# A change to a kernel

A Trainium2 kernel in Tile for eight cores. Each change is traced through the code before it is run; then its result is given, and at the end why.

## The inputs

From the reference program:

~~~python
kernel_name = 'mk_adj_ffn_d1_adj_r2_2343b5'
~~~

The reference program's inputs, by name, type and shape, before any split over the cores:

~~~text
x: bfloat16 [2048, 512]
adj: bfloat16 [2048, 2048]
L0_gnn_W: bfloat16 [8, 512, 64]
L0_gnn_a1: bfloat16 [8, 64]
L0_gnn_a2: bfloat16 [8, 64]
L0_gnn_W1: bfloat16 [256, 512]
L0_gnn_b1: bfloat16 [256]
L0_gnn_W2: bfloat16 [128, 256]
L0_gnn_b2: bfloat16 [128]
L0_gnn_W3: bfloat16 [256, 128]
L0_gnn_b3: bfloat16 [256]
L0_gnn_W4: bfloat16 [512, 256]
L0_gnn_b4: bfloat16 [512]
L0_ffn_gate_W: bfloat16 [512, 8]
L0_ffn_gate_b: bfloat16 [8]
L0_ffn_expert_W: bfloat16 [8, 512, 512]
L0_ffn_expert_b: bfloat16 [8, 512]
~~~

## The kernel

This version passes the check below. Lines that stand in the diff are not repeated here, as marked.

~~~python
import numpy as np
import ml_dtypes
from concourse import mybir
from concourse.replica_groups import get_cc_xor_peer_info
BF = mybir.dt.bfloat16
F32 = mybir.dt.float32
ALU = mybir.AluOpType
AF = mybir.ActivationFunctionType
AX = mybir.AxisListType
ENG = mybir.EngineType
GROUPS = [list(range(8))]
N, F, H, D = 2048, 512, 8, 64
R = 256
def input_shard_spec():
    rows = ("core_a", "core_b", "hbm")
    return {"x": (rows, None), "adj": (rows, None)}
def kernel(tc, ins, outs):
    nc = tc.nc
    out = outs[0]
    with tc.sbuf_pool(name="sb", bufs=1) as sb:
        body(tc, nc, ins, out, sb)
NOSYNC = mybir.DependencyClass.NoSync
# ... lines 23 to 77 stand in the diff
    nc = tc.nc
    with tc.manual_schedule(), tc.sbuf_pool(name="sb", bufs=1) as sb:
        body(tc, nc, ins, outs[0], sb)
def body(tc, nc, ins, out, sb):
    with tc.sbuf_pool(name="fr", bufs=1) as fr:
        env = front(tc, nc, ins, sb, fr)
    rest(tc, nc, out, sb, env)
def front(tc, nc, ins, sb, fr):
    V, A, P, T = nc.vector, nc.scalar, nc.gpsimd, nc.tensor
    def load(name, shape, src, eng=None, dt=BF, pool=None):
# ... lines 88 to 115 stand in the diff
    V.memset(neg1[:], -1.0)
    ones1 = sb.tile([1, 128], BF, name="ones1")
    V.memset(ones1[:], 1.0)
    ones128 = sb.tile([128, 128], BF, name="ones128")
    V.memset(ones128[:], 1.0)
    ones512 = fr.tile([128, 512], BF, name="ones512")
    V.memset(ones512[:], 1.0)
    wpad = sb.tile([128, 2, 2, 128], BF, name="wpad")
# ... lines 124 to 131 stand in the diff
    rs = sb.tile([128, 2], F32, name="l1rs")
    xcT = sb.tile([128, 4, R], BF, name="xcT")
    adjT = sb.tile([128, 16, R], BF, name="adjT")
    W1T = sb.tile([128, 4, 256], BF, name="W1T")
    W2T = sb.tile([128, 2, 128], BF, name="W2T")
    W3T = sb.tile([128, 256], BF, name="W3T")
    W4T = sb.tile([128, 2, 512], BF, name="W4T")
    whb = fr.tile([128, 2, H, D], BF, name="whb")
    dsr = sb.tile([128, 2, 2, 8], F32, name="dsr")
    dss = sb.tile([128, 2, 2, 8], F32, name="dss")
    ed = sb.tile([128, 2, 8], F32, name="ed")
    edr = sb.tile([128, 2, 8], F32, name="edr")
    g = sb.tile([128, 16], F32, name="g")
    X = [sb.tile([128, H, D + 1], BF, name=f"X{t}") for t in range(2)]
    Xa = [sb.tile([128, 8, H, D + 1], BF, name=f"Xa{t}") for t in range(2)]
    ga = sb.tile([128, 8, 16], F32, name="ga")
    wz = sb.tile([128, 512], BF, name="wz")
    gT = sb.tile([128, 16, 128], BF, name="gT")
    wb = sb.tile([128, H, R], BF, name="wb")
    xb = sb.tile([128, 2, F], F32, name="xb")
# ... lines 152 to 169 stand in the diff
        for t in range(2):
            V.bn_stats(out=st[:, t], in_=x[:, t])
            V.bn_aggr(out=mv[:, t], in_=st[:, t])
            V.tensor_scalar(out=xc[:, t], in0=x[:, t], scalar1=mv[:, t, 0:1], scalar2=None, op0=ALU.subtract)
            tposes([xcv[:, t, :, k] for k in range(4)], xcT[:, :, t * 128:(t + 1) * 128], A.copy)
        V.tensor_scalar(out=rs[:], in0=mv[:, :, 1], scalar1=1e-5, scalar2=None, op0=ALU.add)
        P.tensor_tensor(out=rs[:], in0=rs[:], in1=hf[:, 0:2], op=ALU.pow)
        for t in range(2):
            m = ps.tile([128, H, D], F32, name="pm", bufs=4)
# ... lines 179 to 193 stand in the diff
                                                remote_sem=cc.sems[0], repeat="R p f -> S p R f")
            i1 = cc.remote_dma_broadcast_einops(Xa[1][:].rearrange("p r h d -> p r (h d)"), X[1][:].rearrange("p h d -> p (h d)"),
                                                remote_sem=cc.sems[2], repeat="R p f -> S p R f")
            trig = cc.last_trigger
            cc.wait_inc(cc.sems[1], ig, acquire=[ga[:]])
            cc.wait_inc(cc.sems[0], i0, acquire=[Xa[0][:]])
            cc.wait_inc(cc.sems[2], i1, acquire=[Xa[1][:]])
        eW = sb.tile([128, 8, 4, F], BF, name="eW")
# ... lines 202 to 246 stand in the diff
            T.matmul(po[it][:, b, c0:c1], lhsT, rhs, start=((it, b) not in started), stop=last, skip_group_check=True)
            started.add((it, b))
# ... lines 249 to 257 stand in the diff
                             func=AF.Relu, bias=neg1[:])
            elif what == "ts":
                M[j] = at.tile([128, H, R], BF, name="M", bufs=4)
                for h in range(H):
                    V.tensor_scalar(out=M[j][:, h], in0=wb[:, h], scalar1=ga[:, r, t * 8 + h:t * 8 + h + 1], scalar2=1.0,
                                    op0=ALU.mult, op1=ALU.max)
            elif what == "mask":
                PP[j] = at.tile([128, H, R], BF, name="P", bufs=5)
                (P if eng == "p" else V).tensor_tensor(out=PP[j][:], in0=M[j][:], in1=adjT[:, j].unsqueeze(1).broadcast_to([128, H, R]), op=ALU.mult)
            elif what == "E":
                for it in range(2):
                    for b in range(2):
                        acc(it, b, adjT[:, j, it * 128:(it + 1) * 128], Xa[t][:, r, 4 * b:4 * b + 4], 0, 260, False)
            elif what == "main":
                for it in range(2):
                    for h in range(H):
                        b = h // 4
# ... lines 275 to 293 stand in the diff
    h2 = sb.tile([128, R], BF, name="h2")
    h3 = sb.tile([128, 2, R], BF, name="h3")
    x1 = sb.tile([128, 2, F], F32, name="x1")
    xm = sb.tile([128, 2, F], BF, name="xm")
    xmv = xm[:].rearrange("p t (f k) -> p t f k", k=4)
    xmT = sb.tile([128, 4, R], BF, name="xmT")
    st2 = sb.tile([128, 2, 6], F32, name="l2st")
    mv2 = sb.tile([128, 2, 2], F32, name="l2mv")
    rs2 = sb.tile([128, 2], F32, name="l2rs")
    cb = sb.tile([128, 2, 8], F32, name="cb")
    cT = sb.tile([8, 2, 128], BF, name="cT")
# ... lines 305 to 324 stand in the diff
                T.matmul(pm[:, 0:128], W2T[:, k], h1[:, k, TS[t]], start=(k == 0), stop=(k == 1))
            A.activation(out=h2[:, TS[t]], in_=pm[:, 0:128], func=AF.Relu, bias=bcol[:, 2:3])
        def s_3(t):
# ... lines 328 to 450 stand in the diff
~~~

## The check

Each version is built for the chip and then run in the instruction-level simulator with its race detector on. The run must end, and the outputs must be finite and agree with the reference within bounds. A version can fail by a data race, a semaphore race, a deadlock, NaN or inf, wrong values, a read of memory that it has not written, or a refusal by the build. The simulator fills memory that was never written with NaN and refuses most reads of bytes that still belong to an earlier tile. Tile gives a tile its slot at its first write; tiles of one tag take their slots in the order in which the code first writes them, while other ready work may be reordered; a deadlock over slots is found when the kernel is built.

## Change 1, to the kernel above

~~~diff
--- before.py
+++ after.py
@@ -23,55 +23,42 @@
 SYNC = mybir.DependencyClass.Sync
 def after(tc, inst, dep, why):
     tc.add_manual_dep(inst.ins, dep.ins.name, mybir.DependencyInfo(SYNC, mybir.DependencyReason.DATA), reason=why)
-def plan(order):
-    ev = []
-    act = dve = pool = 0.6
-    queue = list(order)
-    z_free = 0.0
-    masks = []
-    done = {}
-    kind = {}
-    total = 22.0
+def plan(order, nb, npool):
+    ev, done, masks = [], {}, []
+    act, dve, pool = 0.0, 0.8, 1.5
+    queue, b, p = list(order), 0, 0
     while queue or masks:
-        if queue and act <= dve + 0.2 and len(masks) < 3:
+        due = sorted(m for m in masks if m[0] <= max(dve, act))
+        if due or not queue:
+            t, j = sorted(masks)[0]
+            masks.remove((t, j))
+            if p < npool and pool <= max(dve, t) + 1.0:
+                p += 1
+                st = max(pool, t + 0.1)
+                pool = st + 4.05
+                done[j] = pool
+                ev.append((st, "mask", j, "p"))
+            else:
+                st = max(dve, t + 0.1)
+                dve = st + 1.2
+                done[j] = dve
+                ev.append((st, "mask", j, "v"))
+        elif b < nb and act <= dve:
             j = queue.pop(0)
-            kind[j] = "B"
-            zt = max(z_free, act - 0.5)
-            ev.append((zt, "z", j, None))
-            st = max(act, zt + 0.6)
-            act = st + 1.85
-            z_free = act
-            ev.append((st, "relu", j, None))
-            ev.append((zt + 0.1, "E", j, None))
+            b += 1
+            ev.append((act, "z", j, None))
+            ev.append((act + 0.01, "E", j, None))
+            ev.append((act + 0.6, "relu", j, None))
+            act += 2.45
             masks.append((act, j))
-            continue
-        ready = [m for m in masks if m[0] <= max(dve, pool)] or (masks if not queue else [])
-        if ready and pool <= dve and pool + 4.2 < total and ready[0][0] <= pool + 1.0:
-            t, j = ready[0]
-            masks.remove(ready[0])
-            st = max(pool, t + 0.1)
-            pool = st + 4.1
-            ev.append((st, "mask", j, "p"))
-            done[j] = pool
-            continue
-        ready = [m for m in masks if m[0] <= dve] or (masks if not queue else [])
-        if ready:
-            t, j = ready[0]
-            masks.remove(ready[0])
-            st = max(dve, t + 0.1)
-            dve = st + 1.2
-            ev.append((st, "mask", j, "v"))
-            done[j] = dve
-            continue
-        if queue:
+        else:
             j = queue.pop(0)
-            kind[j] = "C"
             ev.append((dve, "ts", j, None))
             ev.append((dve + 1.6, "mask", j, "v"))
             dve += 2.8
             done[j] = dve
     for j, t in done.items():
-        ev.append((t + 0.15, "main", j, None))
+        ev.append((t + 0.2, "main", j, None))
     ev.sort(key=lambda e: e[0])
     return ev
 def kernel(tc, ins, outs):
@@ -88,28 +75,31 @@
         t = (pool or sb).tile(shape, dt, name=name)
         (eng or nc.sync).dma_start(out=t[:], in_=src)
         return t
-    x = load("x", [128, 2, F], ins["x"].rearrange("(t p) f -> p t f", p=128))
+    x = sb.tile([128, 2, F], BF, name="x")
+    nc.sync.dma_start(out=x[:, 0], in_=ins["x"][0:128])
+    nc.scalar.dma_start(out=x[:, 1], in_=ins["x"][128:256])
     W = load("W", [128, H, 4, D], ins["L0_gnn_W"].rearrange("h (p k) d -> p h k d", p=128), A, pool=fr)
     ident_d = nc.inline_tensor(np.eye(128).astype(ml_dtypes.bfloat16), name="ident_c")
     ident = load("ident", [128, 128], ident_d[:])
     a2 = load("a2", [128, H, D], ins["L0_gnn_a2"][:, :].unsqueeze(0).broadcast_to([128, H, D]), pool=fr)
     a1 = load("a1", [128, H, D], ins["L0_gnn_a1"][:, :].unsqueeze(0).broadcast_to([128, H, D]), pool=fr)
     adj = load("adj", [128, 2, N], ins["adj"].rearrange("(t p) j -> p t j", p=128), pool=fr)
-    W1 = load("W1", [128, 2, 512], ins["L0_gnn_W1"].rearrange("(t p) f -> p t f", p=128), pool=fr)
-    W2 = load("W2", [128, 256], ins["L0_gnn_W2"][:, :], pool=fr)
-    W3 = load("W3", [128, 2, 128], ins["L0_gnn_W3"].rearrange("(t p) f -> p t f", p=128), pool=fr)
-    W4 = load("W4", [128, 4, 256], ins["L0_gnn_W4"].rearrange("(t p) f -> p t f", p=128), pool=fr)
+    W1 = load("W1", [128, 2, 512], ins["L0_gnn_W1"].rearrange("(t p) f -> p t f", p=128))
+    W2 = load("W2", [128, 256], ins["L0_gnn_W2"][:, :])
+    W3 = load("W3", [128, 2, 128], ins["L0_gnn_W3"].rearrange("(t p) f -> p t f", p=128))
+    W4 = load("W4", [128, 4, 256], ins["L0_gnn_W4"].rearrange("(t p) f -> p t f", p=128))
     b4 = load("b4", [128, F], ins["L0_gnn_b4"][:].unsqueeze(0).broadcast_to([128, F]))
     bcol = sb.tile([128, 5], BF, name="bcol")
     nc.sync.dma_start(out=bcol[:, 0:2], in_=ins["L0_gnn_b1"].rearrange("(t p) -> p t", p=128))
     nc.sync.dma_start(out=bcol[:, 2:3], in_=ins["L0_gnn_b2"].rearrange("(t p) -> p t", p=128))
     nc.sync.dma_start(out=bcol[:, 3:5], in_=ins["L0_gnn_b3"].rearrange("(t p) -> p t", p=128))
+    bcf = sb.tile([128, 5], F32, name="bcf")
     gW = load("gW", [128, 4, 8], ins["L0_ffn_gate_W"].rearrange("(p k) e -> p k e", p=128))
     gb = load("gb", [1, 8], ins["L0_ffn_gate_b"][:].unsqueeze(0))
     eb = load("eb", [8, F], ins["L0_ffn_expert_b"][:, :])
     tri_d = nc.inline_tensor(np.broadcast_to(np.tril(np.ones((8, 8)), -1), (128, 8, 8)).astype(np.float32).copy(), name="tri_c")
     tri = load("tri", [128, 8, 8], tri_d[:], dt=F32)
-    fin = [sb.tile([128, 8, F], BF, name=f"fin{t}") for t in range(2)]
+    fin = [sb.tile([128, 8, n], BF, name=f"fin{n}_{i}") for i, n in enumerate((F, F // 2, F // 2))]
     hf = sb.tile([128, 2], F32, name="hf")
     V.memset(hf[:], -0.5)
     neg1 = sb.tile([128, 1], F32, name="neg1")
@@ -124,8 +114,8 @@
     V.memset(wpad[:], 0.0)
     gpad = fr.tile([128, 16, 128], BF, name="gpad")
     V.memset(gpad[:], 0.0)
-    V.memset(fin[0][:], 0.0)
     P.memset(fin[1][:], 0.0)
+    P.memset(fin[2][:], 0.0)
     xc = sb.tile([128, 2, F], BF, name="xc")
     st = sb.tile([128, 2, 6], F32, name="l1st")
     mv = sb.tile([128, 2, 2], F32, name="l1mv")
@@ -152,18 +142,21 @@
     xcv = xc[:].rearrange("p t (f k) -> p t f k", k=4)
     with tc.psum_pool(name="ps", bufs=1) as ps:
         def tposes(jobs, dst, copy):
-            pt = ps.tile([128, len(jobs) * 128], BF, name="pt", bufs=4)
+            pt = ps.tile([128, 1024], BF, name="pt", bufs=4)[:, 0:len(jobs) * 128]
             for q, src in enumerate(jobs):
                 T.transpose(pt[:, q * 128:(q + 1) * 128], src, ident[:])
-            copy(out=dst, in_=pt[:])
-        def group(gg, copy):
-            tposes([msk[:, it, (4 * gg + q) * 128:(4 * gg + q + 1) * 128] for q in range(4) for it in range(2)],
-                   adjT[:, 4 * gg:4 * gg + 4], copy)
-        def proj(t, s, a):
-            pr = fr.tile([128, H, D], BF, name="prod", bufs=2)
-            V.tensor_tensor(out=pr[:], in0=whb[:, t], in1=a[:], op=ALU.mult)
-            V.tensor_reduce(out=dsr[:, t, s], in_=pr[:], axis=AX.X, op=ALU.add)
-            V.tensor_scalar(out=dss[:, t, s], in0=dsr[:, t, s], scalar1=rs[:, t:t + 1], scalar2=None, op0=ALU.mult)
+            copy(out=dst, in_=pt)
+        order = [2 * r + t for t in range(2) for r in range(8)]
+        def group(gg):
+            pt = ps.tile([128, 4, R], BF, name="pt", bufs=4)
+            for q in range(4):
+                j = order[4 * gg + q]
+                for it in range(2):
+                    T.transpose(pt[:, q, it * 128:(it + 1) * 128], adj[:, it, j * 128:(j + 1) * 128], ident[:])
+            return pt
+        def group_out(gg, pt):
+            j = order[4 * gg]
+            V.tensor_scalar(out=adjT[:, j:j + 7:2], in0=pt[:], scalar1=0.0, scalar2=None, op0=ALU.is_gt)
         warm = ps.tile([128, 512], F32, name="pm", bufs=4)
         for _ in range(11):
             T.matmul(warm[:], ones128[:], ones512[:], start=True, stop=True)
@@ -179,15 +172,35 @@
             for k in range(4):
                 T.matmul(m[:], xcT[:, k, t * 128:(t + 1) * 128], W[:, :, k], start=(k == 0), stop=(k == 3))
             A.copy(out=whb[:, t], in_=m[:])
-        proj(0, 0, a2)
-        A.activation(out=ed[:, 0], in_=dss[:, 0, 0], func=AF.Exp)
-        proj(1, 0, a2)
-        A.activation(out=ed[:, 1], in_=dss[:, 1, 0], func=AF.Exp)
+        adjp = [group(gg) for gg in range(4)]
+        prod = fr.tile([128, 2, 2, H, D], BF, name="prod")
+        for t in range(2):
+            P.tensor_tensor(out=prod[:, t, 1], in0=whb[:, t], in1=a1[:], op=ALU.mult)
+        P.memset(fin[0][:], 0.0)
+        for t in range(2):
+            V.tensor_tensor(out=prod[:, t, 0], in0=whb[:, t], in1=a2[:], op=ALU.mult)
+            V.tensor_reduce(out=dsr[:, t, 0], in_=prod[:, t, 0], axis=AX.X, op=ALU.add)
+        for t in range(2):
+            V.tensor_scalar(out=dss[:, t, 0], in0=dsr[:, t, 0], scalar1=rs[:, t:t + 1], scalar2=None, op0=ALU.mult)
+        for t in range(2):
+            V.tensor_reduce(out=dsr[:, t, 1], in_=prod[:, t, 1], axis=AX.X, op=ALU.add)
+        for t in range(2):
+            V.tensor_scalar(out=dss[:, t, 1], in0=dsr[:, t, 1], scalar1=rs[:, t:t + 1], scalar2=None, op0=ALU.mult)
         A.activation(out=g[:].rearrange("p (t h) -> p t h", t=2), in_=dss[:, :, 0], func=AF.Exp, scale=-0.8)
+        A.activation(out=ed[:], in_=dss[:, :, 0], func=AF.Exp)
+        wv = wpad[:].rearrange("p t u (q c) -> p t u q c", c=32)
+        for u in range(2):
+            A.activation(out=wv[:, :, u, :, u], in_=dss[:, :, 1, u:8:2], func=AF.Exp, scale=-0.8)
+        pt = ps.tile([128, 512], BF, name="pm", bufs=4)
+        for q, (u, t) in enumerate([(0, 0), (0, 1), (1, 0), (1, 1)]):
+            T.transpose(pt[:, q * 128:(q + 1) * 128], wpad[:, t, u], ident[:])
+        A.copy(out=wz[:], in_=pt[:])
         for t in range(2):
             V.tensor_scalar(out=edr[:, t], in0=ed[:, t], scalar1=rs[:, t:t + 1], scalar2=None, op0=ALU.mult)
             V.tensor_copy(out=X[t][:, :, D], in_=ed[:, t])
             V.tensor_tensor(out=X[t][:, :, 0:D], in0=whb[:, t], in1=edr[:, t].unsqueeze(2).broadcast_to([128, H, D]), op=ALU.mult)
+            if t == 0:
+                group_out(0, adjp[0])
         with tc.collective(replica_groups=GROUPS, shared_outs=[Xa[0][:], ga[:], Xa[1][:]], sems=3) as cc:
             ig = cc.remote_dma_broadcast_einops(ga[:], g[:], remote_sem=cc.sems[1], repeat="R p f -> S p R f")
             i0 = cc.remote_dma_broadcast_einops(Xa[0][:].rearrange("p r h d -> p r (h d)"), X[0][:].rearrange("p h d -> p (h d)"),
@@ -202,45 +215,35 @@
         for e in range(8):
             d = nc.sync.dma_start(out=eW[:, e], in_=ins["L0_ffn_expert_W"][e].rearrange("(p k) f -> p k f", p=128))
             after(tc, d, trig, "exchange first")
-        msk = fr.tile([128, 2, N], BF, name="msk")
-        for t in range(2):
-            V.tensor_scalar(out=msk[:, t], in0=adj[:, t], scalar1=0.0, scalar2=None, op0=ALU.is_gt)
-        for t in range(2):
-            proj(t, 1, a1)
-        group(0, A.copy)
-        group(1, A.copy)
-        wv = wpad[:].rearrange("p t u (q c) -> p t u q c", c=32)
-        for u in range(2):
-            A.activation(out=wv[:, :, u, :, u], in_=dss[:, :, 1, u:8:2], func=AF.Exp, scale=-0.8)
-        tposes([wpad[:, t, u] for u in range(2) for t in range(2)], wz[:], V.tensor_copy)
-        V.tensor_copy(out=gpad[:].rearrange("p j (q c) -> p j q c", c=32)[:, :, :, 0:2],
-                      in_=ga[:].rearrange("p r (t q c) -> p (r t) q c", t=2, q=4))
-        for gg in range(2):
-            tposes([gpad[:, 8 * gg + q] for q in range(8)], gT[:, 8 * gg:8 * gg + 8], V.tensor_copy)
         pw = [ps.tile([128, 512], F32, name="pm", bufs=4) for q in range(4)]
         for q in range(4):
             T.matmul(pw[q][:], ones128[32 * q:32 * q + 2], wz[32 * q:32 * q + 2], start=True, stop=True)
-        for q in range(4):
+        P.tensor_copy(out=gpad[:].rearrange("p (t r) (q c) -> p t r q c", t=2, c=32)[:, 0, :, :, 0:2],
+                      in_=ga[:].rearrange("p r (t q c) -> p t r q c", t=2, q=4)[:, 0])
+        P.tensor_copy(out=gpad[:].rearrange("p (t r) (q c) -> p t r q c", t=2, c=32)[:, 1, :, :, 0:2],
+                      in_=ga[:].rearrange("p r (t q c) -> p t r q c", t=2, q=4)[:, 1])
+        tposes([gpad[:, q] for q in range(8)], gT[:, 0:8], A.copy)
+        for q in range(2):
             A.copy(out=wb[:, 2 * q:2 * q + 2], in_=pw[q][:])
-        group(2, V.tensor_copy)
-        group(3, V.tensor_copy)
-        tposes([W1[:, m, k * 128:(k + 1) * 128] for k in range(4) for m in range(2)], W1T[:], V.tensor_copy)
-        tposes([W2[:, k * 128:(k + 1) * 128] for k in range(2)], W2T[:], A.copy)
-        tposes([W3[:, m] for m in range(2)], W3T[:], A.copy)
-        tposes([W4[:, m, k * 128:(k + 1) * 128] for k in range(2) for m in range(4)], W4T[:], V.tensor_copy)
+        group_out(1, adjp[1])
+        for q in range(2, 4):
+            V.tensor_copy(out=wb[:, 2 * q:2 * q + 2], in_=pw[q][:])
+        group_out(2, adjp[2])
+        group_out(3, adjp[3])
+        tposes([gpad[:, 8 + q] for q in range(8)], gT[:, 8:16], V.tensor_copy)
+        P.tensor_copy(out=bcf[:], in_=bcol[:])
         for t in range(2):
             P.tensor_tensor(out=xb[:, t], in0=x[:, t], in1=b4[:], op=ALU.add)
     return dict(locals())
 def rest(tc, nc, out, sb, env):
     V, A, P, T = nc.vector, nc.scalar, nc.gpsimd, nc.tensor
-    (fin, hf, neg1, ones1, ident, adjT, W1T, W2T, W3T, W4T, Xa, ga, wz, gT, wb, xb, bcol, gW, gb, eb, tri, eW) = (env[k] for k in (
-        "fin hf neg1 ones1 ident adjT W1T W2T W3T W4T Xa ga wz gT wb xb bcol gW gb eb tri eW").split())
+    (fin, hf, neg1, ones1, order, ident, adjT, W1, W2, W3, W4, W1T, W2T, W3T, W4T, Xa, ga, wz, gT, wb, xb, bcol, bcf, gW, gb, eb, tri, eW) = (env[k] for k in (
+        "fin hf neg1 ones1 order ident adjT W1 W2 W3 W4 W1T W2T W3T W4T Xa ga wz gT wb xb bcol bcf gW gb eb tri eW").split())
     enc = sb.tile([128, 2, H, D], BF, name="enc")
     with tc.psum_pool(name="psa", bufs=1) as ps, tc.sbuf_pool(name="at", bufs=1) as at:
-        po = [ps.tile([128, 2, 512], F32, name=f"po{it}") for it in range(2)]
-        order = [2 * r + t for t in range(2) for r in range(8)]
-        ev = plan(order)
+        ev = plan(order, 10, 5)
         M, PP, Z = {}, {}, {}
+        po = []
         started = set()
         left = {(it, b): sum(1 for e in ev if e[1] == "main") for it in range(2) for b in range(2)}
         def acc(it, b, lhsT, rhs, c0, c1, last):
@@ -249,9 +252,12 @@
         for _, what, j, eng in ev:
             r, t = j // 2, j % 2
             if what == "z":
+                first = not Z
                 Z[j] = ps.tile([128, 4, 512], F32, name="z")
                 for q in range(4):
-                    T.matmul(Z[j][:, q], gT[32 * q:32 * q + 2, j], wz[32 * q:32 * q + 2], start=True, stop=True)
+                    T.matmul(Z[j][:, q], gT[32 * q:32 * q + 2, t * 8 + r], wz[32 * q:32 * q + 2], start=True, stop=True)
+                if first:
+                    po += [ps.tile([128, 2, 512], F32, name=f"po{it}") for it in range(2)]
             elif what == "relu":
                 M[j] = at.tile([128, H, R], BF, name="M", bufs=4)
                 A.activation(out=M[j][:].rearrange("p h i -> p (h i)"), in_=Z[j][:].rearrange("p q i -> p (q i)"),
@@ -275,19 +281,21 @@
                         if h % 4 == 0:
                             left[it, b] -= 1
                         acc(it, b, PP[j][:, h, it * 128:(it + 1) * 128], Xa[t][:, r, h], (h % 4) * 65, (h % 4) * 65 + 65, left[it, b] == 0)
+        HN = []
         for it in range(2):
             pov = po[it][:, :, 0:260].rearrange("p b (h d) -> p b h d", d=65)
             rc = at.tile([128, 2, 4], F32, name="rc", bufs=2)
             V.reciprocal(out=rc[:], in_=pov[:, :, :, 64])
-            hn = at.tile([128, 2, 4, D], F32, name="hn", bufs=2)
-            hr = at.tile([128, 2, 4, D], F32, name="hr", bufs=2)
-            hm = at.tile([128, 2, 4, D], F32, name="hm", bufs=2)
+            hn = at.tile([128, 2, 4, D], BF, name="hn", bufs=2)
+            hm = at.tile([128, 2, 4, D], BF, name="hm", bufs=2)
             for b in range(2):
                 V.tensor_tensor(out=hn[:, b], in0=pov[:, b, :, 0:64], in1=rc[:, b].unsqueeze(2).broadcast_to([128, 4, D]), op=ALU.mult)
             A.activation(out=hm[:], in_=hn[:], func=AF.Exp)
-            V.tensor_scalar(out=hr[:], in0=hn[:], scalar1=0.0, scalar2=-1.0, op0=ALU.max, op1=ALU.add)
-            V.scalar_tensor_tensor(out=enc[:, it].rearrange("p h d -> p (h d)"), in0=hm[:].rearrange("p b h d -> p (b h d)"), scalar=1.0,
-                                   in1=hr[:].rearrange("p b h d -> p (b h d)"), op0=ALU.min, op1=ALU.add)
+            HN.append((hn, hm))
+        for it in range(2):
+            hn, hm = HN[it]
+            V.tensor_scalar(out=hm[:], in0=hm[:], scalar1=1.0, scalar2=-1.0, op0=ALU.min, op1=ALU.add)
+            V.tensor_tensor(out=enc[:, it].rearrange("p (b h) d -> p b h d", b=2), in0=hm[:], in1=hn[:], op=ALU.max)
     encT = sb.tile([128, 4, R], BF, name="encT")
     ev = enc[:].rearrange("p t h d -> p t (h d)")
     h1 = sb.tile([128, 2, R], BF, name="h1")
@@ -305,20 +313,29 @@
     fo = sb.tile([128, 2, F], BF, name="fo")
     TS = [slice(0, 128), slice(128, 256)]
     with tc.psum_pool(name="ps2", bufs=1) as ps:
+        wmt = ps.tile([128, 512], F32, name="wm")
+        def keep_warm(n):
+            for _ in range(n):
+                T.matmul(wmt[:], ident[:], eW[:, 0, 0], start=True, stop=True)
         pbig = lambda: ps.tile([128, F], F32, name="pm", bufs=4)
-        ptile = lambda: ps.tile([128, 4, 128], BF, name="pt", bufs=2)
+        ptile = lambda: ps.tile([128, 8, 128], BF, name="pt", bufs=2)[:, 0:4]
+        def wtr(jobs, dst):
+            pt = ps.tile([128, 8, 128], BF, name="pt", bufs=2)[:].rearrange("p a b -> p (a b)")
+            for q, src in enumerate(jobs):
+                T.transpose(pt[:, q * 128:(q + 1) * 128], src, ident[:])
+            A.copy(out=dst, in_=pt[:, 0:128 * len(jobs)])
         def s_tr(t):
             pt = ptile()
             for k in range(4):
                 T.transpose(pt[:, k], ev[:, t, k * 128:(k + 1) * 128], ident[:])
-            V.tensor_copy(out=encT[:, :, TS[t]], in_=pt[:])
+            V.tensor_copy(out=encT[:, :, TS[t]], in_=pt)
         def s_1(t):
             pm = pbig()
             for m in range(2):
                 for k in range(4):
                     T.matmul(pm[:, TS[m]], W1T[:, k, m * 128:(m + 1) * 128], encT[:, k, TS[t]], start=(k == 0), stop=(k == 3))
-            for m in range(2):
-                A.activation(out=h1[:, m, TS[t]], in_=pm[:, TS[m]], func=AF.Relu, bias=bcol[:, m:m + 1])
+            A.activation(out=h1[:, 0, TS[t]], in_=pm[:, TS[0]], func=AF.Relu, bias=bcol[:, 0:1])
+            V.tensor_scalar(out=h1[:, 1, TS[t]], in0=pm[:, TS[1]], scalar1=bcf[:, 1:2], scalar2=0.0, op0=ALU.add, op1=ALU.max)
         def s_2(t):
             pm = pbig()
             for k in range(2):
@@ -328,123 +345,167 @@
             pm = pbig()
             for m in range(2):
                 T.matmul(pm[:, TS[m]], W3T[:, m * 128:(m + 1) * 128], h2[:, TS[t]], start=True, stop=True)
-            for m in range(2):
-                A.activation(out=h3[:, m, TS[t]], in_=pm[:, TS[m]], func=AF.Relu, bias=bcol[:, 3 + m:4 + m])
+            A.activation(out=h3[:, 0, TS[t]], in_=pm[:, TS[0]], func=AF.Relu, bias=bcol[:, 3:4])
+            V.tensor_scalar(out=h3[:, 1, TS[t]], in0=pm[:, TS[1]], scalar1=bcf[:, 4:5], scalar2=0.0, op0=ALU.add, op1=ALU.max)
         def s_4(t):
             pm = pbig()
             for k in range(2):
                 T.matmul(pm[:], h3[:, k, TS[t]], W4T[:, k], start=(k == 0), stop=(k == 1))
             V.tensor_tensor(out=x1[:, t], in0=pm[:], in1=xb[:, t], op=ALU.add)
+        def s_bn(t):
             V.bn_stats(out=st2[:, t], in_=x1[:, t])
+        def s_rs(t):
             V.bn_aggr(out=mv2[:, t], in_=st2[:, t])
             V.tensor_scalar(out=rs2[:, t:t + 1], in0=mv2[:, t, 1:2], scalar1=1e-5, scalar2=None, op0=ALU.add)
             P.tensor_tensor(out=rs2[:, t:t + 1], in0=rs2[:, t:t + 1], in1=hf[:, 0:1], op=ALU.pow)
-        def s_5(t):
+        def s_xm(t):
             V.tensor_scalar(out=xm[:, t], in0=x1[:, t], scalar1=mv2[:, t, 0:1], scalar2=rs2[:, t:t + 1],
                             op0=ALU.subtract, op1=ALU.mult)
+        def s_xt(t):
             pt = ptile()
             for k in range(4):
                 T.transpose(pt[:, k], xmv[:, t, :, k], ident[:])
-            A.copy(out=xmT[:, :, TS[t]], in_=pt[:])
+            A.copy(out=xmT[:, :, TS[t]], in_=pt)
         PG = {}
+        pgm = ps.tile([128, 16], F32, name="pg")
         def s_g(t):
-            PG[t] = ps.tile([128, 8], F32, name="pg", bufs=2)
-            T.matmul(PG[t][:], ones1[:], gb[:], start=True, stop=False)
+            PG[t] = pgm[:, 8 * t:8 * t + 8]
+            T.matmul(PG[t], ones1[:], gb[:], start=True, stop=False)
             for k in range(4):
-                T.matmul(PG[t][:], xmT[:, k, TS[t]], gW[:, k], start=False, stop=(k == 3))
+                T.matmul(PG[t], xmT[:, k, TS[t]], gW[:, k], start=False, stop=(k == 3))
         def small(name, shape):
             return sb.tile(shape, F32, name=name, bufs=2)
+        CBB = {}
         def s_g2(t):
             sc = small("sc", [128, 8])
-            V.tensor_scalar(out=sc[:], in0=PG[t][:], scalar1=1e-4, scalar2=None, op0=ALU.max)
+            V.tensor_scalar(out=sc[:], in0=PG[t], scalar1=1e-4, scalar2=None, op0=ALU.max)
+            yield
             mx = small("mx", [128, 1])
             V.tensor_reduce(out=mx[:], in_=sc[:], axis=AX.X, op=ALU.max)
+            yield
             sh = small("sh", [128, 8])
             sm = small("sm", [128, 1])
             V.tensor_scalar(out=sh[:], in0=sc[:], scalar1=mx[:], scalar2=None, op0=ALU.subtract)
+            yield
             A.activation(out=sh[:], in_=sh[:], func=AF.Exp, accum_out=sm[:])
             gt = small("gt", [128, 8, 8])
             ge = small("ge", [128, 8, 8])
             other = sc[:].unsqueeze(1).broadcast_to([128, 8, 8])
             me = sc[:].unsqueeze(2).broadcast_to([128, 8, 8])
             V.tensor_tensor(out=ge[:], in0=other, in1=me, op=ALU.is_ge)
+            yield
             V.tensor_tensor(out=gt[:], in0=other, in1=me, op=ALU.is_gt)
+            yield
             V.tensor_tensor(out=ge[:], in0=ge[:], in1=tri[:], op=ALU.mult)
+            yield
             V.tensor_tensor(out=gt[:], in0=gt[:], in1=ge[:], op=ALU.max)
+            yield
             rk = small("rk", [128, 8])
             V.tensor_reduce(out=rk[:], in_=gt[:], axis=AX.X, op=ALU.add)
+            yield
             V.reciprocal(out=sm[:], in_=sm[:])
+            yield
             pr = small("pr", [128, 8])
             V.tensor_scalar(out=pr[:], in0=sh[:], scalar1=sm[:], scalar2=0.1, op0=ALU.mult, op1=ALU.max)
+            yield
             tt = small("tt", [128, 1])
             cu = small("cu", [128, 8])
             V.scalar_tensor_tensor(out=cu[:], in0=rk[:], scalar=1.5, in1=pr[:], op0=ALU.is_lt, op1=ALU.mult)
+            yield
             V.tensor_reduce(out=tt[:], in_=cu[:], axis=AX.X, op=ALU.add)
+            yield
             V.reciprocal(out=tt[:], in_=tt[:])
+            yield
             V.tensor_scalar(out=cb[:, t], in0=cu[:], scalar1=tt[:], scalar2=0.5, op0=ALU.mult, op1=ALU.mult)
+            yield
             cbb = sb.tile([128, 8], BF, name="cbb", bufs=2)
             V.tensor_copy(out=cbb[:], in_=cb[:, t])
-            return cbb
-        def s_g3(t, cbb):
-            pc = ps.tile([8, 128], BF, name="pg", bufs=2)
-            T.transpose(pc[:], cbb[:], ident[:])
-            V.tensor_copy(out=cT[:, t], in_=pc[:])
+            yield
+            CBB[t] = cbb
+        def s_g3(t):
+            pc = ps.tile([128, 8, 128], BF, name="pt", bufs=2)[0:8, 0]
+            T.transpose(pc, CBB[t][:], ident[:])
+            V.tensor_copy(out=cT[:, t], in_=pc)
         ACC = {}
-        def expert_mm(t, e):
-            pm = pbig()
+        def expert_mm(t, e, cs=slice(0, F)):
+            pm = pbig()[:, 0:cs.stop - cs.start]
             for k in range(4):
-                T.matmul(pm[:], xmT[:, k, TS[t]], eW[:, e, k], start=(k == 0), stop=(k == 3))
+                T.matmul(pm, xmT[:, k, TS[t]], eW[:, e, k, cs], start=(k == 0), stop=(k == 3))
             return pm
-        def expert_acc(t, e, pm, last):
-            nx = None if last else sb.tile([128, F], F32, name=f"acc{t}", bufs=2)
-            dst = fo[:, t] if last else nx[:]
-            V.scalar_tensor_tensor(out=dst, in0=pm[:], scalar=cb[:, t, e:e + 1], in1=ACC[t][:], op0=ALU.mult, op1=ALU.add)
-            ACC[t] = nx
-        def bias_mm(t):
-            pm = pbig()
-            T.matmul(pm[:], cT[:, t], eb[:], start=True, stop=True)
-            ACC[t] = sb.tile([128, F], F32, name=f"acc{t}", bufs=2)
-            V.tensor_tensor(out=ACC[t][:], in0=pm[:], in1=x1[:, t], op=ALU.add)
-        def send(cc, t):
+        def expert_acc(t, e, pm, cs=slice(0, F)):
+            n = cs.stop - cs.start
+            if e == 7:
+                dst = fo[:, t, cs]
+            else:
+                nx = sb.tile([128, F], F32, name="acc", bufs=3)[:, 0:n]
+                dst = nx
+            V.scalar_tensor_tensor(out=dst, in0=pm, scalar=cb[:, t, e:e + 1], in1=ACC[t, cs.start], op0=ALU.mult, op1=ALU.add)
+            ACC[t, cs.start] = dst
+        def bias_mm(t, cs=slice(0, F)):
+            pm = pbig()[:, 0:cs.stop - cs.start]
+            T.matmul(pm, cT[:, t], eb[:, cs], start=True, stop=True)
+            ACC[t, cs.start] = sb.tile([128, F], F32, name="acc", bufs=3)[:, 0:cs.stop - cs.start]
+            V.tensor_tensor(out=ACC[t, cs.start], in0=pm, in1=x1[:, t, cs], op=ALU.add)
+        def send(cc, i, t, cs, dst):
             for arm in tc.SwitchCoreId([ENG.Pool], n=128):
                 r = arm.logical % 8
                 if r != 0:
                     pi = get_cc_xor_peer_info(arm.logical, r)
-                    cc.remote_dma(fin[t][:, r], fo[:, t], remote_sem=cc.sems[t],
+                    cc.remote_dma(dst[:, r], fo[:, t, cs], remote_sem=cc.sems[i],
                                   pid=pi.peer_pid, routing_id=pi.peer_routing_id, dma_engine_mask=pi.peer_dma_mask)
                 else:
-                    if t == 0:
-                        cc.wait_entry_barrier(synchronizes=[fin[0][:], fin[1][:]])
+                    if i == 0:
+                        cc.wait_entry_barrier(synchronizes=[f[:] for f in fin])
                     tot = sum(bin(get_cc_xor_peer_info(arm.logical + q, q).peer_dma_mask).count("1") for q in range(1, 8))
-                    cc.wait_inc(cc.sems[t], tot, acquire=[fin[t][:]])
+                    cc.wait_inc(cc.sems[i], tot, acquire=[dst[:]])
             ov = out.rearrange("(r t p) f -> p t r f", p=128, t=2)
-            nc.sync.dma_start(out=ov[:, t, 0], in_=fo[:, t])
-            nc.sync.dma_start(out=ov[:, t, 1:8], in_=fin[t][:, 1:8])
+            nc.sync.dma_start(out=ov[:, t, 0, cs], in_=fo[:, t, cs])
+            nc.sync.dma_start(out=ov[:, t, 1:8, cs], in_=dst[:, 1:8])
+        wtr([W1[:, m, k * 128:(k + 1) * 128] for k in range(4) for m in range(2)], W1T[:])
+        wtr([W2[:, k * 128:(k + 1) * 128] for k in range(2)], W2T[:])
+        wtr([W3[:, m] for m in range(2)], W3T[:])
+        wtr([W4[:, m, k * 128:(k + 1) * 128] for k in range(2) for m in range(4)], W4T[:])
+        keep_warm(4)
         for f in (s_tr, s_1, s_2, s_3):
             for t in range(2):
                 f(t)
+                keep_warm(1)
         s_4(0)
+        s_bn(0)
+        keep_warm(3)
         s_4(1)
-        s_5(0)
+        keep_warm(8)
+        s_rs(0)
+        s_bn(1)
+        s_xm(0)
+        s_xt(0)
+        s_rs(1)
         s_g(0)
         p0 = [expert_mm(0, 0)]
-        s_5(1)
-        cbb = s_g2(0)
+        s_xm(1)
+        g0 = s_g2(0)
+        for _ in g0:
+            pass
         p0 += [expert_mm(0, 1)]
+        s_xt(1)
         s_g(1)
         p0 += [expert_mm(0, 2)]
-        s_g3(0, cbb)
+        s_g3(0)
         bias_mm(0)
-        cbb = s_g2(1)
+        g1 = s_g2(1)
         for e in range(8):
-            expert_acc(0, e, p0[e], e == 7)
+            expert_acc(0, e, p0[e])
             if e + 3 < 8:
                 p0.append(expert_mm(0, e + 3))
-            if e == 3:
-                s_g3(1, cbb)
-        with tc.collective(replica_groups=GROUPS, shared_outs=[fin[0][:], fin[1][:]], sems=2) as cc:
-            send(cc, 0)
-            bias_mm(1)
-            for e in range(8):
-                expert_acc(1, e, expert_mm(1, e), e == 7)
-            send(cc, 1)
+            for _ in range(4):
+                next(g1, None)
+            if e == 6:
+                s_g3(1)
+        halves = [slice(0, 256), slice(256, 512)]
+        with tc.collective(replica_groups=GROUPS, shared_outs=[f[:] for f in fin], sems=3) as cc:
+            send(cc, 0, 0, slice(0, F), fin[0])
+            for c, cs in enumerate(halves):
+                bias_mm(1, cs)
+                for e in range(8):
+                    expert_acc(1, e, expert_mm(1, e, cs), cs)
+                send(cc, 1 + c, 1, cs, fin[1 + c])
~~~

### Trace

1. The diff, hunk by hunk.
 - `plan`: takes `nb`, `npool`; new event times. Touches tags "M" (4), "P" (5), "z" (1).
 - Loads: `x` as two DMAs; `W1`..`W4` move from `fr` to `sb`; `bcf` added; `fin` becomes widths 512, 256, 256.
 - Memsets: `fin[1]`, `fin[2]` and later `fin[0]` on Pool.
 - Front: `pt` is 2 KiB; four adjacency tiles held in PSUM; `msk` gone; `prod` [128,2,2,8,64]; `wz` transposes use tag "pm".
 - Exchange tail: `gpad` copies on Pool, laid out (t r); weight transposes leave.
 - `rest`: env list, lazy `po`, `z` index `t * 8 + r`, ELU in bf16.
 - ps2: "wm" 1 bank, "pm" 4, "pt" 2, "pg" 1; generator `s_g2`; `acc` bufs=3; three sends, three semaphores.

2. Can the new `plan` order block on slots? Trip 1: act 0 <= dve 0.8, so item k0 gets z 0, E 0.01, relu 0.6, act 2.45. Trip 2: k0 is due at once; pool 1.5 <= 3.45, so its mask is on Pool at 2.55, done 6.6. Trip 3: k1 is "ts" at 0.8, mask 2.4. Then k2: relu 3.05, mask 5.0 on V; k3: relu 5.5, Pool mask 7.45, done 11.5; k4: ts 6.2, mask 7.8; k5: relu 7.95, mask 9.9.
 Middle: k6 relu 10.4, Pool mask 12.35, done 16.4; k7 ts 11.1; k8 relu 12.85, mask 14.8; k9 relu 15.3, Pool mask 17.25, done 21.3; k10 ts 16.0, mask 17.6; k11 relu 17.75, mask 19.7. Last: k12 relu 20.2, Pool mask 22.15, done 26.2; k13 ts 20.9, mask 22.5; k14 relu 22.65, mask 24.6; k15 ts 25.8, mask 27.4. Ten relu items and five Pool masks result, as `plan(order, 10, 5)` asks.

3. Tag "M", four slots: k4 writes at 6.2, after k0's mask, issued 2.55; k5 at 7.95, after k1's, 2.4; k9 at 15.3, after k5's, 9.9; k15 at 25.8, after k11's, 19.7. Every release is earlier in the list.
 Tag "P", five slots, first written k1, k0, k2, k3 and so on: k5 at 9.9 comes after main k1 at 3.8; k8 at 14.8 after main k3 at 11.7; k11 at 19.7 after main k6 at 16.6; k14 at 24.6 after main k9 at 21.5. Tag "z": the z at 2.45 follows the relu at 0.6, the z at 4.9 follows 3.05. All edges run forward through the list, so no cycle arises.

4. Is `po` used before it exists? The first event is z at 0.0, which runs `po += [...]`; the first E is at 0.01. Z takes 4 banks and `po` 4, making 8. The first matmul into each `po[it][:, b]` is E over 0..260 with start, and each (it, b) is its own bank, so no other group's start clears it. `left` starts at 16 and reaches 0 at k15's main, after every E.

5. Front PSUM: "pt" 4 banks plus "pm" 4 is 8. Two `xcT` tiles come first; four `group` tiles then need both released by `A.copy`, which are earlier. The first `gpad` transpose tile needs one adjacency tile back: `group_out(0, adjp[0])` precedes it on V. The second needs a slot too: `group_out(1, adjp[1])` precedes it. "pm" sees warm, two projections, the `wz` tile, then four `pw`; the last of these needs `A.copy(out=wz[:], ...)`, on which the `pw` matmuls depend anyway.

6. Indices. `order` starts 0,2,4,6, so `adjT[:, 0:7:2]` is right; the later groups give 8:15:2, 1:8:2 (1,3,5,7) and 9:16:2, the last ending at index 15. Masking after the transpose gives the same 0/1 values. `gpad` index t*8+r agrees with `gT[..., t * 8 + r]`. The `wz` column order (u,t) matches Z's column u*256 + i, with partition 32q+u nonzero only there. Copies from flat [128,1024] into [128,4,256] keep 1024 elements; this pairing was also used for `W1T` before.

7. Operands. The Pool work (`prod`, `gpad`, `bcf`, memsets) is on SBUF only; the Trainium skill's PSUM page bars GpSimd from PSUM, and none of these touches it. `bcf` is float32 and written in front before `s_1`. `dsr` sums bf16 products into float32. `hn` has one PSUM input; so has `expert_acc`.

8. Is the exchange still complete? X0 and X1 are written on V before the broadcasts, with `group_out(0)` between them needing only PE transposes. All three sends precede the three `wait_inc` calls, so cores do not wait in a ring. `gpad` reads `ga`, acquired by the wait on sems[1].

9. Space: front loses `msk` (8 KiB) and gains 2 KiB of `prod`; moving W1..W4 shifts 5 KiB from `fr` to `sb`. In `rest`, `at` loses 8 KiB (six 2 KiB tiles become four of 1 KiB) and `acc` shrinks from 8 to 6 KiB. Neither phase grows.

10. ELU: max(min(exp(x),1)-1, x) equals x for x>0 and exp(x)-1 for x<0. Does bf16 `hm` cost too much? Near 1 bf16 steps are 2^-8 below, so errors reach about 0.002 absolute in `enc`; they pass through the FFN and are added to a float32 residual. The bounds are not printed; a gate flip is imaginable but each core's result is otherwise bf16 too. This stays a small risk.

11. ps2 banks: 1+4+2+1 = 8. Does `PG[1]` harm `PG[0]` in one bank? `s_g(1)` starts with `start=True`, which per the Trainium skill's PSUM page clears bits, not data; group 0 is already closed, and V read `PG[0]` into `sc` earlier in code. The ScalarE and VectorE halves of `pm` in `s_1` and `s_3` share a bank, but they belong to one tile and same-bank pairs are serialised.

12. Generator: `s_g2` has 15 yields, and `CBB[t] = cbb` runs on the 16th `next`. Four calls for e=0..3 make 16, so `CBB[1]` exists before e == 6. For t=0 the `for` loop exhausts it. "pm" holds e0, e1, e2 and the bias tile: 4; e3 can be issued once the `V.tensor_tensor` of `bias_mm(0)` frees one.

13. `acc`: one old and one new tile are live, a third spare; only columns 0:n are written and read. At e == 7 the target is `fo`.

14. Sends: sems 0, 1, 2 each carry one transfer set and one wait. `dst[:, r]` is [128,256] against `fo[:, 1, cs]` of 256. `fin[0..2]` are all memset, so idle cores store zeros. The entry barrier at i == 0 names all three. Core 0's Pool blocks on sems[0], but no later V or PE step needs Pool. Output halves cover 0..512.

15. `keep_warm` writes an unread bank of its own from `ident` and loaded `eW`; all on one engine.

16. No fault was found. The riskiest new access is the fifth and sixth "pt" tiles against four held adjacency tiles, closed by `group_out(0, adjp[0])` before the exchange. The leftover doubt is bf16 ELU precision. The forecast is a pass.

Verdict before the run: it passes the check (chance of passing: 85 in 100).

### Result

The version passed the check.

## Why change 1 passed

A near version deadlocked:

~~~text
concourse.bass_interp.DeadlockException: Deadlock detected!
Tile pg_1041 (needed by I-1042, InstMatmult from kernel.py::426) is waiting for a slot of tag 'pg' (without tag= or offset=, a tile's tag is its name) of pool 'ps2' (bufs=1); all of that tag's slots are held by pg_1030.
If the tiles on a line above must be live at the same time, raise bufs= for their tag or give some of them another tag.
Core 0, ins I-1043, InstTensorCopy from kernel.py::427 deadlocked waiting for instruction I-1042, InstMatmult from kernel.py::426 to complete in instruction I-1043
[cut]
~~~

From that version to this one:

~~~diff
--- before.py
+++ after.py
@@ -321,5 +321,5 @@
         ptile = lambda: ps.tile([128, 8, 128], BF, name="pt", bufs=2)[:, 0:4]
         def wtr(jobs, dst):
-            pt = ps.tile([128, 8 * 128], BF, name="pt", bufs=2)
+            pt = ps.tile([128, 8, 128], BF, name="pt", bufs=2)[:].rearrange("p a b -> p (a b)")
             for q, src in enumerate(jobs):
                 T.transpose(pt[:, q * 128:(q + 1) * 128], src, ident[:])
@@ -368,9 +368,10 @@
             A.copy(out=xmT[:, :, TS[t]], in_=pt)
         PG = {}
+        pgm = ps.tile([128, 16], F32, name="pg")
         def s_g(t):
-            PG[t] = ps.tile([128, 8], F32, name="pg")
-            T.matmul(PG[t][:], ones1[:], gb[:], start=True, stop=False)
+            PG[t] = pgm[:, 8 * t:8 * t + 8]
+            T.matmul(PG[t], ones1[:], gb[:], start=True, stop=False)
             for k in range(4):
-                T.matmul(PG[t][:], xmT[:, k, TS[t]], gW[:, k], start=False, stop=(k == 3))
+                T.matmul(PG[t], xmT[:, k, TS[t]], gW[:, k], start=False, stop=(k == 3))
         def small(name, shape):
             return sb.tile(shape, F32, name=name, bufs=2)
@@ -378,5 +379,5 @@
         def s_g2(t):
             sc = small("sc", [128, 8])
-            V.tensor_scalar(out=sc[:], in0=PG[t][:], scalar1=1e-4, scalar2=None, op0=ALU.max)
+            V.tensor_scalar(out=sc[:], in0=PG[t], scalar1=1e-4, scalar2=None, op0=ALU.max)
             yield
             mx = small("mx", [128, 1])
@@ -423,7 +424,7 @@
             CBB[t] = cbb
         def s_g3(t):
-            pc = ps.tile([8, 128], BF, name="pg")
-            T.transpose(pc[:], CBB[t][:], ident[:])
-            V.tensor_copy(out=cT[:, t], in_=pc[:])
+            pc = ps.tile([128, 8, 128], BF, name="pt", bufs=2)[0:8, 0]
+            T.transpose(pc, CBB[t][:], ident[:])
+            V.tensor_copy(out=cT[:, t], in_=pc)
         ACC = {}
         def expert_mm(t, e, cs=slice(0, F)):
~~~

The easiest place to break is tag slots in ps2, where 1 + 4 + 2 + 1 tiles fill all 8 banks. The code decides it, with Tile's slot rule: when all of its tag's slots are held, a tile gets a slot only once a holder's last access, read or write, has finished, and under `tc.manual_schedule()` that access must not sit behind the waiter.

In the near version `PG[t]` and `pc` shared tag 'pg' with bufs=1. The code order is `s_g(1)`, `s_g3(0)`, `bias_mm(0)`, then the first `next(g1, None)`. So pg_1041, the transpose output of I-1042, waits for pg_1030, which is `PG[1]`: with one slot, the holder is the 'pg' tile first written just before `pc`. Its reader, `V.tensor_scalar(out=sc[:], ...)` of `s_g2(1)`, comes after I-1043, the copy into `cT`, on VectorE. I-1043 waits for I-1042, which closes the cycle.

Here `pc` takes tag "pt". Its two slots last held the `s_xt(0)` and `s_xt(1)` tiles, each released by an earlier `A.copy`. `pgm` holds both gate columns, so no later 'pg' tile exists. The tag of `pc` is the decisive line: `pgm` alone would still block a `pc` under 'pg' (by reading, not run). The kernel before the change had `bufs=2` on 'pg', which let `pc` take the slot of `PG[0]`.

On a chip. No chip run of this version is shown, and a pass in the simulator leaves that open.

The trace in hindsight. The forecast was right. Steps 2 to 5 and 12 did most of the work: the recounted event times, "M" and "P" releases, front "pt" slots and 16 `next` calls hold. Step 11 counted banks and cleared the `PG` columns, but no step followed the "pt" slots into `s_g3`, where the near version broke.

Step 14 is false: "Core 0's Pool blocks on sems[0]". Here `cc.wait_inc` without `block_collective=True` holds no engine; later accesses of `dst` wait. Step 16 is incomplete in "closed by `group_out(0, adjp[0])`" for both tiles: the second `gpad` tile needs a further release, which `group_out(1, adjp[1])` gives, as step 5 had it, or the first one's `A.copy`.

Step 10 rested on unprinted bounds; the pass settles that bf16 doubt for the simulator.

To carry over. When PSUM tiles are squeezed into fewer slots in a manually scheduled kernel, list each tag's tiles in first-write order and check that the last access releasing each slot does not come, on its engine's queue, behind an instruction waiting for the new tile.
